# Layer-one hub loop: earlier start of the first neighbour gathers, later key building for round 0, more selection jobs per trip

A Trainium2 kernel in Tile, reviewed for correctness before it was run.

## The reference

~~~python
import numpy as np
import jax
import jax.numpy as jnp
def _softmax(x, axis=-1):
    return jax.nn.softmax(x, axis=axis)
def _gelu(x):
    return jax.nn.gelu(x, approximate=True)
def _silu(x):
    return jax.nn.silu(x)
def _sigmoid(x):
    return jax.nn.sigmoid(x)
def _layernorm(x, axis=-1, eps=1e-5):
    m = jnp.mean(x, axis=axis, keepdims=True)
    v = jnp.var(x, axis=axis, keepdims=True)
    return (x - m) / jnp.sqrt(v + eps)
def _scatter_add(tgt, idx, src, axis=0):
    return tgt.at[idx].add(src)
def _segment_sum(src, seg, n):
    return jax.ops.segment_sum(src, seg, n)
kernel_name = 'mk_adj_resnorm_d1_adj_64_67bb22'
def setup_inputs(seed: int = 0):
    np.random.seed(seed)
    _w = jnp.asarray
    def _rec_inputs():
        import jax
        import jax.numpy as jnp
        _gk = jax.random.key(seed)
        x = -0.000929 + 1 * jax.random.normal(jax.random.fold_in(_gk, 1), (8, 2048, 64), jnp.float32)
        _w = (1.0 + jnp.arange(2048, dtype=jnp.float32)) ** -0.5
        _w = _w / _w.mean()
        _pij = jnp.clip(0.00390625 * _w[:, None] * _w[None, :], 0.0, 1.0)
        _a = jax.random.uniform(jax.random.fold_in(_gk, 2), (2048, 2048)) < _pij
        adj = _a.astype(jnp.int32)
        return x, adj
    x, adj = _rec_inputs()
    def _L0_gnn_setup():
        import jax, jax.numpy as jnp
        import numpy as np
        NEG = -1e+16
        LN_EPS = 1e-05
        def _gat_layer(h, mask, b):
            scores = jnp.einsum('...nd,...md->...nm', h, h)
            scores = jnp.where(mask, scores, NEG)
            attn = jax.nn.softmax(scores, axis=-1)
            return jnp.einsum('...nm,...md->...nd', attn, h) + b
        key = jax.random.key(seed)
        ks = jax.random.split(key, 6)
        B, N, C, H, D = (8, 2048, 64, 4, 64)
        x = jax.random.normal(ks[0], (B, N, C), dtype=jnp.float32)
        graph = jax.random.randint(ks[1], (N, N), 0, 2, dtype=jnp.int32)
        bnd_h = float(np.sqrt(6.0 / (C + D)))
        Wh = jax.random.uniform(ks[2], (H, D, C), jnp.float32, -bnd_h, bnd_h)
        bh = jnp.zeros((H, D), jnp.float32)
        bnd_o = float(np.sqrt(6.0 / (H * D + D)))
        Wo = jax.random.uniform(ks[3], (D, H * D), jnp.float32, -bnd_o, bnd_o)
        bo = jnp.zeros((D,), jnp.float32)
        gamma = jnp.ones((D,), jnp.float32)
        beta = jnp.zeros((D,), jnp.float32)
        return {'x': x, 'graph': graph, 'Wh': Wh, 'bh': bh, 'Wo': Wo, 'bo': bo, 'gamma': gamma, 'beta': beta}
    _L0_gnn_all = _L0_gnn_setup()
    _L0_gnn_in = {k: v for k, v in _L0_gnn_all.items() if k in ('Wh', 'bh', 'Wo', 'bo', 'gamma', 'beta', )}
    del _L0_gnn_all
    return {
        "x": x,
        "adj": adj,
        "L0_gnn_Wh": _L0_gnn_in["Wh"],
        "L0_gnn_bh": _L0_gnn_in["bh"],
        "L0_gnn_Wo": _L0_gnn_in["Wo"],
        "L0_gnn_bo": _L0_gnn_in["bo"],
        "L0_gnn_gamma": _L0_gnn_in["gamma"],
        "L0_gnn_beta": _L0_gnn_in["beta"],
    }
def reference(x, adj, L0_gnn_Wh, L0_gnn_bh, L0_gnn_Wo, L0_gnn_bo, L0_gnn_gamma, L0_gnn_beta):
    import jax
    import jax.numpy as jnp
    def _L0_gnn_ref(x, graph, Wh, bh, Wo, bo, gamma, beta):
        import jax, jax.numpy as jnp
        import numpy as np
        NEG = -1e+16
        LN_EPS = 1e-05
        def _gat_layer(h, mask, b):
            scores = jnp.einsum('...nd,...md->...nm', h, h)
            scores = jnp.where(mask, scores, NEG)
            attn = jax.nn.softmax(scores, axis=-1)
            return jnp.einsum('...nm,...md->...nd', attn, h) + b
        B, N, C = x.shape
        H, D, _ = Wh.shape
        mask = graph + jnp.eye(N, dtype=graph.dtype) > 0
        h = jnp.einsum('bnc,hdc->bhnd', x, Wh)
        out_h = _gat_layer(h, mask[None, None], bh[None, :, None, :])
        cat = jnp.transpose(out_h, (0, 2, 1, 3)).reshape(B, N, H * D)
        z = jax.nn.leaky_relu(cat, negative_slope=0.2)
        h2 = jnp.einsum('bnk,dk->bnd', z, Wo)
        out2 = _gat_layer(h2, mask[None], bo)
        z2 = jax.nn.leaky_relu(out2, negative_slope=0.2)
        mu = jnp.mean(z2, axis=-1, keepdims=True)
        var = jnp.mean(jnp.square(z2 - mu), axis=-1, keepdims=True)
        out = (z2 - mu) * jax.lax.rsqrt(var + LN_EPS) * gamma + beta
        return out
    x = _layernorm(x + _L0_gnn_ref(x, adj, L0_gnn_Wh, L0_gnn_bh, L0_gnn_Wo, L0_gnn_bo, L0_gnn_gamma, L0_gnn_beta), axis=-1)
    return x
~~~

## The kernel before

This version passed the check below.

Parts that the change does not touch are left out, as marked.

~~~python
from contextlib import ExitStack
import math
import concourse.bass as bass
import concourse.tile as tile
from concourse import mybir
from concourse.masks import make_identity
from concourse._compat import with_exitstack
F32 = mybir.dt.float32
I32 = mybir.dt.int32
BF16 = mybir.dt.bfloat16
U8 = mybir.dt.uint8
U16 = mybir.dt.uint16
AF = mybir.ActivationFunctionType
OP = mybir.AluOpType
AX = mybir.AxisListType
NEG = -1e16
EPS = 1e-5
SLOPE = 0.2
FMAX = 3.4028234663852886e38
HUB = 60
BASE = 59
SET = 13
ROT = 72
SHIFT1 = 78.0
SHIFT2 = 62.0
LOG_TOP = 83.0
LOG_LOW = -63.0
@with_exitstack
def general_kernel(ctx: ExitStack, tc: tile.TileContext, x, adj, Wh, bh, Wo, bo, gamma, beta, out):
    nc = tc.nc
    B, N, C = x.shape
    H, D, _ = Wh.shape
    P = 128
    NB = N // P
    GI = 2
    GR = GI * P
    NG = NB // GI
    HP = H // 2
    HALF = N // 2
    const = ctx.enter_context(tc.tile_pool(name="const", bufs=1))
    big = ctx.enter_context(tc.tile_pool(name="big", bufs=1))
    epool = ctx.enter_context(tc.tile_pool(name="epool", bufs=4 * GI))
    work = ctx.enter_context(tc.tile_pool(name="work", bufs=1))
    small = ctx.enter_context(tc.tile_pool(name="small", bufs=8))
    psum = ctx.enter_context(tc.tile_pool(name="psum", bufs=2, space=bass.MemoryType.PSUM))
    def slot(dtype, name):
        return epool.tile([P, N], dtype, tag="e", name=name)
    def bank(name):
        return psum.tile([P, 512], F32, tag="t", name=name)
# ... lines 50 to 56 left out
    ident = const.tile([P, P], F32, name="ident")
    make_identity(nc, ident)
    whT = const.tile([P, H * D], F32, name="whT")
    woT = const.tile([P, HP, D], F32, name="woT")
    bh2 = const.tile([P, HP], F32, name="bh2")
    bo2 = const.tile([P, 1], F32, name="bo2")
    gam = const.tile([P, D], F32, name="gam")
    bet = const.tile([P, D], F32, name="bet")
    mhalf = const.tile([P, 2 * GI], F32, name="mhalf")
# ... lines 66 to 72 left out
    def transpose_x(bp, st):
        xT[bp] = big.tile([P, N], F32, tag="xT", name=f"xT{bp}", bufs=2)
# ... lines 75 to 99 left out
    hNs = [big.tile([P, NB, 3, D], F32, name=f"hN{k}") for k in range(2)]
    h2N = big.tile([P, NB, 3, D], F32, name="h2N")
    h2T = big.tile([P, N], F32, name="h2T")
# ... lines 103 to 105 left out
    def load_mask(r):
# ... lines 107 to 110 left out
        bias[r] = const.tile([P, N], BF16, name=f"bias{r}")
        nc.gpsimd.tensor_scalar(bias[r], st, 0.0, NEG, OP.is_le, OP.mult)
    class Unit:
# ... lines 114 to 117 left out
        def prepare(self):
            if self.second:
                self.hT, self.hN = h2T, h2N
                return
            if self.bp not in xT:
                transpose_x(self.bp, x0)
            n, rows = self.n, slice(self.b2 * C, (self.b2 + 1) * C)
            w = whT[rows, self.hp * P:(self.hp + 1) * P]
            xt = xT[self.bp]
            self.hT = big.tile([P, N], F32, tag="hT", name=f"hT{n}")
# ... lines 128 to 131 left out
            self.hN = hNs[n % 2]
            for c in range(NB // 4):
                p = bank(f"pn{n}_{c}")
                for k in range(4):
# ... lines 136 to 141 left out
        def scores(self, g, step):
# ... lines 143 to 145 left out
            if half == 0:
                if r not in bias:
                    load_mask(r)
                for j in range(2):
                    self.E[g, i, j] = (slot(F32, f"e{n}_{g}_{i}_{j}"),
                                       small.tile([P, 2], F32, tag="mx", name=f"mx{n}_{g}_{i}_{j}"))
            ps = [psum.tile([P, HALF], F32, tag="s", name=f"s{n}_{g}_{step}_{j}") for j in range(2)]
# ... lines 153 to 167 left out
        def values(self, g, between):
            n = self.n
            O = [psum.tile([P, GR], F32, tag=f"o{j}", name=f"o{n}_{g}_{j}", bufs=1) for j in range(2)]
            def turned(m):
# ... lines 172 to 176 left out
                t = work.tile([P, 512], F32, tag="et", name=f"et{n}_{g}_{m}", bufs=2)
# ... lines 178 to 182 left out
            t = None
            for m in range(NB):
                if m % 4 == 0:
                    between(m // 4)
                if t is None:
                    t = turned(m)
                ahead = turned(m + 1) if m + 1 < NB else None
                for j in range(2):
                    nc.tensor.matmul(O[j], self.hN[:, m, j:j + 2, :].rearrange("p a d -> p (a d)"),
                                     t[:, j * GR:(j + 1) * GR], start=(m == 0), stop=(m == NB - 1))
                t = ahead
            for i in range(GI):
# ... lines 195 to 197 left out
            rz = work.tile([P, GR], F32, tag="rz", name=f"rz{n}_{g}")
            z = work.tile([P, GR], F32, tag="z", name=f"z{n}_{g}")
# ... lines 200 to 224 left out
        def finish(self, g, z):
# ... lines 226 to 232 left out
            y = work.tile([P, K, D], F32, tag="y", name=f"y{n}_{g}", bufs=2)
            def norm(src, tag):
                st = small.tile([P, 4, K], F32, tag="st", name=f"st{n}_{g}_{tag}", bufs=2)
                sq = work.tile([P, K, D], F32, tag="rz", name=f"sq{n}_{g}_{tag}")
# ... lines 237 to 260 left out
    todo = [(u, g) for u in units for g in range(NG)]
    started = False
    rest = None
    xst = None
    for k, (u, g) in enumerate(todo):
        if not started:
            if rest is not None:
                rest()
                rest = None
# ... lines 270 to 273 left out
        v, gv = todo[k + 1] if k + 1 < len(todo) else (None, 0)
        started = v is not None and not (v.second and gv == 0)
        if started and gv == 0:
            v.prepare()
# ... lines 278 to 282 left out
        def between(s):
            nonlocal rest
            if started:
                v.scores(gv, s)
            if s == 1 and rest is not None:
                rest()
                rest = None
# ... lines 290 to 292 left out
def fast_kernel(ctx: ExitStack, tc: tile.TileContext, x, adj, Wh, bh, Wo, bo, gamma, beta, out, flag):
    nc = tc.nc
    B, N, C = x.shape
    H, D, _ = Wh.shape
    P = 128
    NB = N // P
    Q = B // 2
    HP = H // 2
    K1 = D + 1
    PW = 2 * K1
    ROW = Q * PW
    PO = 2 * (D + 1)
    NS = (N - BASE) // SET
    NG = (NS + 1) // 2
    M = SET * H
    GM = 2 * Q * SET
    SEG, KEEP = 8, 32
    S10 = 9
    FIRST = 6 * S10
    NR = (NS + FIRST - 1) // FIRST
    HALFN = N // 2
    NHB = (NS + S10 - 1) // S10
    assert NS * SET == N - BASE and HUB % 4 == 0 and BASE <= HUB <= 64 and NS % S10 == 0 and (NS - ROT) % S10 == 0
    def firsts(s0, n):
        while n > 0:
# ... lines 318 to 331 left out
    const = ctx.enter_context(tc.tile_pool(name="const", bufs=1))
    dram = ctx.enter_context(tc.tile_pool(name="scratch", bufs=1, space=bass.MemoryType.DRAM))
    stage = ExitStack()
    early = stage.enter_context(tc.tile_pool(name="early", bufs=1))
    ROWS = 10
    rowp = stage.enter_context(tc.tile_pool(name="rowp", bufs=ROWS))
    work = stage.enter_context(tc.tile_pool(name="work", bufs=2))
    begin = ExitStack()
    psum = begin.enter_context(tc.tile_pool(name="psum", bufs=2, space=bass.MemoryType.PSUM))
    def two(name, tag="s", **kw):
        return psum.tile([P, 2, 512], F32, tag=tag, name=name, **kw)
    def half(k):
        return slice(k * 64, (k + 1) * 64)
    def rows_tile(name):
        return rowp.tile([P, Q, PW], F32, tag="rows", name=name)
# ... lines 347 to 349 left out
    ident = const.tile([P, P], F32, name="ident")
    make_identity(nc, ident)
    identb = const.tile([P, P], BF16, name="identb")
    nc.vector.tensor_copy(identb, ident)
    share = [const.tile([P, n], F32, name=f"share{k}") for k, n in enumerate([HALFN, HALFN, HALFN, 512, 512, 2 * 488])]
    wnat = share[3][:, :H * C].rearrange("p (h c) -> p h c", h=H)
    whT = early.tile([P, H * D], F32, name="whT")
    gram = early.tile([P, H, P], F32, name="gram")
    wos = share[3][:D, H * C:H * C + H * D]
    woT = early.tile([P, HP, D], F32, name="woT")
    bhp = early.tile([P, HP], F32, name="bhp")
    bob = early.tile([P, 2, D], F32, name="bob")
    gam = const.tile([P, D], F32, name="gam")
    bet = const.tile([P, D], F32, name="bet")
    table1 = dram.tile([N, ROW], F32, name="table1")
    table2 = dram.tile([N, ROW], F32, name="table2")
    NV = (NS + 7) // 8
    rall = const.tile([P, NG + 2, 8], F32, name="rall")
    rall2 = const.tile([P, NV + 1, 8], F32, name="rall2")
    xT = early.tile([P, Q, N], F32, name="xT")
    own = const.tile([P, Q, NS * SET], F32, name="own")
    ownh = const.tile([P, 2, 2 * HUB], F32, name="ownh")
    keysi = const.tile([P, NS], I32, name="keysi")
    index = const.tile([P, NS], I32, name="index")
    mask = const.tile([P, NS, M], U8, name="mask")
    maskh = const.tile([P, NB, HUB * H], U8, name="maskh")
    maskt = const.tile([P, NHB, HUB], U8, name="maskt")
    es = [early.tile([P, 964], F32, name=f"e{k}") for k in range(2)]
    rowts = [early.tile([P, PW], F32, name=f"rowt{k}") for k in range(4)]
    over = const.tile([P, 12], F32, name="over")
    shifts = const.tile([P, 4], F32, name="shifts")
    ones = const.tile([P, 1], F32, name="ones")
    bits = const.tile([P, SET], I32, name="bits")
    xrow = {}
    def start_x(i):
        t = xrow[i] = rows_tile(f"x{i}")
        nc.vector.memset(t[:, :, 0:PW:PW - 1], 1.0)
    def load_x(i):
# ... lines 388 to 395 left out
    def save_x(i):
        nc.sync.dma_start(out=table1[i * P:(i + 1) * P, :], in_=xrow[i].rearrange("n q c -> n (q c)"))
    NCH = HALFN
    in_round = [min(FIRST, NS - FIRST * r) for r in range(NR)]
# ... lines 400 to 403 left out
    hubraw = [early.tile([HUB, NCH], I32, tag="raw", name=f"hubraw{k}", bufs=3) for k in range(2)]
# ... lines 405 to 422 left out
    powers = early.tile([120, P], BF16, name="powers")
    number = share[2].bitcast(BF16).rearrange("p (h c) -> p h c", h=2)
    adds = early.tile([P, 32], BF16, name="adds")
    def make_powers():
# ... lines 427 to 432 left out
        count = held["count"] = work.tile([P, 2, 512], F32, tag="xTg", name="count", bufs=3).rearrange("p a b -> p (a b)").bitcast(I32)
# ... lines 434 to 448 left out
    def weights():
        pw = two("pw")
        for h in range(H):
            for r in range(2):
# ... lines 453 to 460 left out
    def more_weights():
        po = two("po")
        for hp in range(HP):
            nc.tensor.matmul(po[:, 0, hp * D:(hp + 1) * D], wos[:, hp * P:(hp + 1) * P], ident[:D, :D], start=True, stop=True)
# ... lines 465 to 468 left out
    def leaky(cat, n, name):
        z = work.tile([P, HP, 2, n], F32, tag="z", name=name, bufs=3)
# ... lines 471 to 486 left out
    HW = HUB * H
    HV = HW // 4
# ... lines 489 to 497 left out
    def hub_mask(k):
        pm = two(f"pm{k}")[:, 0, :8 * HUB]
        for m in range(8):
            nc.tensor.matmul(pm[:, m * HUB:(m + 1) * HUB], hubm[:, (8 * k + m) * P:(8 * k + m + 1) * P],
# ... lines 502 to 510 left out
    def hub_mask_sets(b0):
        pm = two(f"pms{b0}")[:, 0, :]
        n = min(8, NHB - b0)
        for b in range(b0, b0 + n):
# ... lines 515 to 520 left out
    def hub_columns():
        py = two("pyh")
        for t in range(2):
            for h in range(H):
# ... lines 525 to 528 left out
    def turn_x(i):
        tp = two(f"px{i}")
        turn(tp[:, 0, :], xrow[i])
        nc.scalar.copy(xT[:, :, i * P:(i + 1) * P], tp[:, 0, :].rearrange("c (q n) -> c q n", q=Q))
    def hub_scores(i, lower):
        sps = [two(f"sh{i}_{t}") for t in range(2)]
        for sp in [sp for sp, low in zip(sps, lower) if low]:
            for p in range(2):
                nc.tensor.matmul(sp[:, p, :2 * HW], hubm[:, i * P:(i + 1) * P], lows.rearrange("p k n h -> p (k n h)"),
                                 start=True, stop=False, skip_group_check=True)
        for t, (sp, low) in enumerate(zip(sps, lower)):
            for k in range(2):
                for p in range(2):
                    for r in range(2):
                        nc.tensor.matmul(sp[half(r), p, k * HW:(k + 1) * HW],
                                         xT[half(p), 2 * t + k, i * P + r * 64:i * P + (r + 1) * 64],
                                         yh[half(p), t, k * HW:(k + 1) * HW], start=not low, stop=True, skip_group_check=low)
        return sps
    def hub_lift(i, t, sp, lower):
# ... lines 548 to 556 left out
    def hub_values(i, t):
        for v in range(2):
            for k in range(2):
                for p in range(2):
                    for u in range(2):
                        c0 = (2 * p + k) * HW + (2 * v + u) * HV
                        nc.tensor.matmul(hubo[t][half(u), v, k * PO + p * K1:k * PO + (p + 1) * K1], hub_es[i % 2][t][:, c0:c0 + 64],
                                         xrow[i][:, 2 * t + k, sums(p)], start=(i == 0 and k == 0 and p == 0),
                                         stop=(i == NB - 1), skip_group_check=True)
    def hub_end(t):
        op = hubo[t][:, :, :2 * PO].rearrange("a v (k c) -> a v k c", k=2)
# ... lines 568 to 574 left out
    HN = 2 * HUB
    FREE = 2 * GM
# ... lines 577 to 620 left out
    def load_adj(r, t, m):
# ... lines 622 to 624 left out
        raw = early.tile([120, NCH], I32, tag="raw", name=f"raw{r}_{t}_{m}", bufs=3)
# ... lines 626 to 628 left out
        if m == 0:
            ahead[r, t] = early.tile([120, 2, HALFN + 80], BF16, tag="a", name=f"a{r}_{t}", bufs=5)
# ... lines 631 to 634 left out
        if m == 1:
# ... lines 636 to 638 left out
            for h in range(2):
# ... lines 640 to 646 left out
                c = (n0 + f - h) // 2
                assert c + w <= NS
                ones_at(a[:np_, h, :7 * NS].rearrange("p (k c) -> p k c", c=NS)[:, 1:, c:c + w], [[-2 * ns, 6], [-2, w]], -2 * ns - f)
                n0 = BASE + NS + s0
# ... lines 651 to 656 left out
    def keep_keys(dst, pk, copy):
        w = HALFN // (SEG // 2)
        copy(dst.rearrange("p (j q) -> p j q", q=w), pk.rearrange("p b c -> p (b c)").rearrange("p (q j) -> p j q", q=w))
    def make_keys(r, t3, new):
        n = in_round[r]
        groups = [(t, min(S10, n - S10 * t)) for t in range(3 * t3, min(3 * t3 + 3, (n + S10 - 1) // S10))]
        pk = new(f"pk{r}_{t3}")
        for b in range(2):
            for i, (t, ns) in enumerate(groups):
                for h in range(2):
                    c = (2 * t3 + h) * 32
                    nc.tensor.matmul(pk[c:c + 32, b, :], powers_of(ns, t % 3), ahead[r, t][:ns * SET, h, b * 512:(b + 1) * 512],
                                     start=(i == 0), stop=False, tile_position=(0, c))
            for h in range(2):
                c = (2 * t3 + h) * 32
                nc.tensor.matmul(pk[c:c + 32, b, :], adds, number[:, h, b * 512:(b + 1) * 512],
                                 start=False, stop=True, tile_position=(0, c))
        part = slice(2 * t3 * 32, (2 * t3 + 2) * 32)
        keep_keys(keys[r % 2][part, :], pk[part], nc.vector.tensor_copy if r == 0 else nc.scalar.copy)
    def pick(r):
# ... lines 677 to 679 left out
        def top(src, dst, last):
            def job():
                nc.vector.max(out=dst, in_=src)
                if not last:
                    nc.vector.match_replace(out=src, in_to_replace=dst, in_values=src, imm_value=-1.0)
            return job
        for j in range(ns):
            for i in range(KEEP // 8):
# ... lines 688 to 700 left out
        def slots():
            nc.vector.tensor_copy(over[:, 2 * r + 1:2 * r + 2], best[:, P - 1:P])
            pb = two(f"pb{r}")[:, 0, :] if r == 0 else bank[0]
            nc.tensor.transpose(pb[:, :P], best, ident)
            for c, a, n in runs:
                nc.vector.tensor_copy(keysi[:, a:a + n], pb[:, c:c + n])
            t = work.tile([P, 14, SET], I32, tag="member", name=f"spare{r}").rearrange("p s k -> p (s k)")
            nc.vector.tensor_scalar(index[:, s0:s0 + n_r], keysi[:, s0:s0 + n_r], N - 1, None, OP.bitwise_and)
            nc.vector.tensor_scalar(t[:, :n_r], keysi[:, s0:s0 + n_r], float(N), float(N), OP.is_lt, OP.mult)
            nc.vector.tensor_tensor(index[:, s0:s0 + n_r], index[:, s0:s0 + n_r], t[:, :n_r], OP.add)
        slots.turns = True
        todo.append(slots)
        def members(a, b):
            def job():
                w = b - a
                t = work.tile([P, 14, SET], I32, tag="member", name=f"member{a}")
                nc.vector.tensor_tensor(t[:, :w], keysi[:, a:b].unsqueeze(2).to_broadcast([P, w, SET]),
                                        bits.unsqueeze(1).to_broadcast([P, w, SET]), OP.bitwise_and)
                nc.vector.tensor_scalar(mask[:, a:b, :].rearrange("p s (k h) -> p (s k) h", h=H),
                                        t[:, :w].rearrange("p s k -> p (s k)").unsqueeze(2).to_broadcast([P, w * SET, H]),
                                        0.0, 255.0, OP.is_equal, OP.mult)
            return job
        for a in range(s0, s0 + n_r, 14):
            todo.append(members(a, min(a + 14, s0 + n_r)))
# ... lines 725 to 727 left out
    LEAD = 9
    RING = 4 * LEAD
    def place(s):
        return (s + 1) % NS
    def pair(s):
        return 0 if s == NS - 1 else (s + 2) // 2
    def gather(table, s, layer, new):
        t = rows[layer, s] = new(f"g{layer}_{s}")
        if layer == 1:
            s = set0(s // 2) + s % 2
        bound = {} if layer == 2 and place(s) < RING else dict(bounds_check=N - 1, oob_is_err=False)
        nc.gpsimd.indirect_dma_start(out=t.rearrange("n q c -> n (q c)"), out_offset=None, in_=table,
                                     in_offset=bass.IndirectOffsetOnAxis(ap=index[:, s:s + 1], axis=0), **bound)
    def own_rows(m):
        s0, w = quad(m)
        t = held["x", m] = work.tile([P, 2 * GM], F32, tag="xo", name=f"xo{m}", bufs=2)
# ... lines 744 to 749 left out
    def keep_columns(g, cat):
        n = quad(g // 2)[1] * Q * SET
        if g % 2 == 0:
            held["y", g // 2] = work.tile([P, 2 * GM, H], F32, tag="yg", name=f"y{g // 2}", bufs=2)
# ... lines 754 to 772 left out
    OQ = 256
    RC = 64 + M
# ... lines 775 to 783 left out
    def invert(g, op):
        v = op.rearrange("a j (k c) -> a (j k) c", k=2)[:, :, :2 * (D + 2)].rearrange("a w (s c) -> a w s c", s=2)
        osb = held["o", g] = work.tile([P, 4, 2, D], F32, tag="osb", name=f"osb{g}")
# ... lines 787 to 796 left out
    def keep_values(g, op):
        ot = held["ot", g] = work.tile([P, H, GM], F32, tag="ot", name=f"otb{g}")
# ... lines 799 to 807 left out
                dst = ph[half(p), :].rearrange("k (w s n) -> k s w n", w=4, s=2)
                nc.tensor.matmul(dst, woT[:, hp, :], src, start=(hp == 0), stop=(hp == HP - 1))
    def keep_own(g, ph):
        t = held["own", g] = work.tile([P, GM], F32, tag="own", name=f"own{g}")
        nc.vector.tensor_copy(t, ph)
        nc.gpsimd.tensor_copy(own[:, :, set0(g) * SET:(set0(g) + 2) * SET].rearrange("c q (j n) -> c j q n", j=2),
                              t.rearrange("c (j q n) -> c j q n", j=2, q=Q))
    def second_rows(g, pr):
        nc.tensor.transpose(pr, held.pop(("own", g)), ident)
    def keep_rows(g, pr):
        r = rowts[g % 4]
        nc.vector.tensor_tensor(r[:GM, 1:1 + P], pr, bob[:GM].rearrange("n p d -> n (p d)"), OP.add)
        dst = table2[BASE:, :].rearrange("(n s) (q c) -> s q n c", s=NS, q=Q)
        for j in range(2):
            (nc.scalar if j and g >= NG - 2 else nc.sync).dma_start(out=dst[set0(g) + j], in_=r[j * Q * SET:(j + 1) * Q * SET])
    xbs = [early.tile([P, 8, D], F32, name="xb"), share[5][:, :8 * D].rearrange("p (b d) -> p b d", b=8)]
    table3 = dram.tile([NV + 1, P, 8 * D], F32, name="table3")
    def nodes(v, ap, tile):
        four = tile.rearrange("(t n) b d -> n t b d", n=32)
        for a in range(2):
            s = 8 * v + 4 * a
            w = min(4, NS - s)
            if w <= 0:
                continue
            for t in range(4):
                p0 = t * 32 + a * SET
                rest = ap[2 * (t % 2) + t // 2::4, BASE:, :].rearrange("f (k s) c -> k f s c", s=NS)[1:, :, s:s + w, :]
                yield (tile[p0 + 1:p0 + SET].rearrange("p (f w) c -> p f (w c)", f=2)[:, :, :w * D],
                       rest.rearrange("k f s c -> k f (s c)"))
            for s1, node, n in firsts(s, w):
                for t in range(2):
                    k0 = s1 - s
                    yield (four[a * SET][2 * t:2 * t + 2].rearrange("u (f w) c -> u f (w c)", f=2)[:, :, k0 * D:(k0 + n) * D],
                           ap.rearrange("(f u v) n c -> v u f (n c)", f=2, u=2)[t, :, :, node * D:(node + n) * D])
    def load_own(v):
        t = xbs[v % len(xbs)]
        if v == NV:
            for p in range(2):
                nc.sync.dma_start(out=t[p * 64:p * 64 + HUB, :Q], in_=x[p::2, :HUB, :].rearrange("q n c -> n q c"))
            return
        for dst, src in nodes(v, x, t):
            nc.sync.dma_start(out=dst, in_=src)
    def add_beta(v):
        t = xbs[v % len(xbs)]
        nc.vector.tensor_tensor(t, t, bet.unsqueeze(1).to_broadcast([P, 8, D]), OP.add)
        nc.sync.dma_start(out=table3[v], in_=t.rearrange("p b d -> p (b d)"))
    todo = {}
    def more(n):
        for _ in range(n):
            if pieces:
                load_adj(*pieces.pop(0))
    make_powers()
    nc.gpsimd.memset(over, 0.0)
    nc.gpsimd.memset(cand, 0.0)
    make_lows()
    more(2)
    turn_x(0)
    weights()
    hub_links()
    hub_columns()
    load_x(2)
    load_x(3)
    picks = []
    def some(n):
        for _ in range(n):
            if picks:
                picks.pop(0)()
    def turns():
        return bool(picks) and getattr(picks[0], "turns", False)
    hub_es = [es, [work.tile([P, 2, 512], F32, tag="xTg", name=f"eh{k}", bufs=3).rearrange("p a b -> p (a b)") for k in range(2)]]
    for e in es + hub_es[1]:
        nc.vector.memset(e[:, 4 * HW:964], 1.0)
    saved = 0
    LOOK = 5
    hubo += [two(f"oh{t}", "o") for t in range(2)]
    for i in range(NB):
        if ROWS <= i + 4 < NB:
            start_x(i + 4)
        if i + 4 < NB:
            load_x(i + 4)
        if i == NB - 1:
            assert not any(getattr(job, "turns", False) for job in picks)
            for g in range(LOOK - 2):
                for j in range(2):
                    gather(table1, 2 * g + j, 1, rows_tile)
                if g == 0:
                    own_rows(0)
                    own_rows(1)
        more(2 if i < 5 or i == NB - 1 else 1)
        for _ in range(0 if i < 4 else 1 if i < 9 else 2):
            if saved < min(i + 2, NB):
                save_x(saved)
                saved += 1
        if i == 9:
            load_parameters()
            nc.gpsimd.memset(rall[:, NG:, :], 1.0)
            nc.gpsimd.memset(rall2, 1.0)
            for k in range(SET):
                nc.gpsimd.memset(bits[:, k:k + 1], N << k)
            nc.gpsimd.memset(shifts[:, 2:3], EPS)
            nc.gpsimd.memset(ones, 1.0)
            for t in rowts + xbs[:1]:
                nc.gpsimd.memset(t, 1.0)
        lower = [i < 2 or i > 13 or i > 4 and t == 0 for t in range(2)]
        sp = hub_scores(i, lower)
        for t in range(2):
            hub_lift(i, t, sp[t], lower[t])
            if t == 0 and 9 <= i < 13:
                hub_by_sets(i - 9)
            some(2)
        if i == 0:
            turn_x(1)
            hub_mask(0)
            make_numbers()
        else:
            for t in range(2):
                hub_values(i - 1, t)
        if i == 1:
            hub_mask(1)
        if i + 2 < NB:
            turn_x(i + 2)
        if i == 1:
            more_weights()
        if i in (2, 4):
            make_keys(0, (i - 2) // 2, two)
            if i == 4:
                picks = pick(0)
        if i == 13:
            make_keys(1, 0, two)
        if i in (12, 13, 14):
            hub_mask_sets((i - 12) * 8)
    tp = two("t_0")
    for j in range(2):
        turn(tp[:, j, :], rows[1, j])
    held["T", 1, 0] = work.tile([P, 2, 512], F32, tag="xTg", name="xTg0", bufs=3)
    nc.scalar.copy(held["T", 1, 0], tp)
    for g in range(2):
        cat = two(f"cat_{g}")
        columns(g, cat)
        keep_columns(g, cat)
    for t in range(2):
        hub_values(NB - 1, t)
    assert saved == NB
    rest = [job for job in picks if getattr(job, "later", False)]
    for job in picks:
        if job not in rest:
            job()
    for t in range(2):
        hub_end(t)
    for e in es:
        nc.vector.memset(e[:, 16 * M:16 * M + 64 - M], 1.0)
    begin.close()
    psumk = ctx.enter_context(tc.tile_pool(name="psumk", reuse_waits="tile", bufs=1, space=bass.MemoryType.PSUM))
    bank = [psumk.tile([P, 512], F32, name=f"bank{k}") for k in range(2)]
    begin = ExitStack()
    psum1 = begin.enter_context(tc.tile_pool(name="psum1", reuse_waits="tile", bufs=1, space=bass.MemoryType.PSUM))
    def one(name, tag):
        return psum1.tile([P, 2, 512], F32, tag=tag, name=name)
    def late_two(name):
        return one(name, "S")
    NU = (NS + 3) // 4
    sets = [[NS - 1]] + [list(range(4 * u, 4 * u + 4)) for u in range(NU - 1)]
    assert NS % 8 == 1
    def side(u):
        return (u - 1) % 2 if u else 0
    bd = [t.rearrange("p (k q n) -> p k q n", k=4, q=Q) for t in (share[2][:, :512], share[2][:, 512:], share[4])]
    es2 = [t.rearrange("p (b k n) -> p b k n", b=2 * Q, k=4) for t in share[:2]]
    esh = [share[5][:, k * 488:(k + 1) * 488] for k in range(2)]
    ownb = share[3][:, :Q * 2 * HUB].rearrange("c (q p n) -> c q p n", q=Q, p=2)
    linked = maskh[:, 1:10, :].rearrange("p m n -> p (m n)")[:, :NS * SET].rearrange("p (s k) -> p s k", k=SET)
    def spread_own(u):
        w = len(sets[u])
        for p in range(2):
            src = own[half(p), :, sets[u][0] * SET:(sets[u][0] + w) * SET]
            nc.scalar.copy(bd[u % 3][half(p), :w, :, 16 * p:16 * p + SET], src.rearrange("c q (k n) -> c k q n", k=w))
    def clear_own():
        nc.vector.memset(ownb, 0.0)
        for p in range(2):
            nc.vector.tensor_copy(ownb[half(p), :, p, :], ownh[half(p)].rearrange("c t (k n) -> c (t k) n", k=2))
    def clear_ends():
        nc.vector.memset(es2[0][:, :, :, 2 * SET:], 1.0)
        nc.vector.memset(es2[0][:, :, :1, SET:2 * SET], 1.0)
    def link():
        for k in (slice(0, RING - 1), slice(NS - 1, NS)):
            nc.vector.tensor_scalar(index[:, k], index[:, k], N - 1, None, OP.bitwise_and)
        nc.vector.tensor_scalar(linked, mask.rearrange("p s (k h) -> p s k h", h=H)[:, :, :, 0], 0.0, None, OP.is_equal)
    W2 = D + 2
    hub_order = [NHB] + list(range(NHB))
    oh2 = bank[1]
    def hub_block(k, t):
        b = hub_order[k]
        rows["h", k] = t
        n = BASE if b == NHB else hub_sets(b)[1] * SET
        s0 = b * S10
        src = table2[:BASE, :] if b == NHB else table2[BASE:, :].rearrange("(k s) c -> s k c", s=NS)[s0:s0 + n // SET]
        nc.sync.dma_start(out=t.rearrange("n q c -> n (q c)")[:n], in_=src)
    def hub_scores2(k, sp):
        b = hub_order[k]
        n = BASE if b == NHB else hub_sets(b)[1] * SET
        held["sh", k] = sp
        for q in range(Q):
            if b == NHB:
                keys = ownh[:, q // 2, q % 2 * HUB:q % 2 * HUB + n]
            else:
                keys = own[:, q, b * S10 * SET:b * S10 * SET + n]
            nc.tensor.matmul(sp[:n, q * 2 * HUB:(q + 1) * 2 * HUB], keys, ownb[:, q, :, :].rearrange("c p n -> c (p n)"),
# ... lines 1014 to 1044 left out
    ahead_of_second = ([clear_own] + [lambda t=t: nc.vector.memset(t, 0.0) for t in bd + es2] + [clear_ends, link] +
                       [lambda u=u: spread_own(u) for u in range(1, 3)] + [clear_esh])
    picks = rest
    ready, done = FIRST, FIRST
    todo3 = [(1, 1, 1), (10, 2, 0), (14, 2, 1)]
    nc.gpsimd.memset(rowh, 1.0)
    for i in range(-3, NG + 3):
# ... lines 1052 to 1066 left out
        if 0 < i + 2 < NG:
            t = held["T", 1, i + 2] = work.tile([P, 2, 512], F32, tag="xTg", name=f"xTg{i + 2}", bufs=3)
# ... lines 1069 to 1072 left out
        if 0 <= i < NG:
            op = one(f"o{i}", "O")
            values(i, op)
            invert(i, op)
        if 0 <= i + LOOK < NG and i > -3:
            for j in range(2):
                gather(table1, 2 * (i + LOOK) + j, 1, rows_tile)
        if NG - LOOK <= i < NG - 1:
            for j in range(2):
                k = 2 * (i - NG + LOOK) + j
                hub_block(k, rows_tile(f"gh{k}"))
        if i + 6 < NG and i % 2 == 0 and i >= -2:
            own_rows((i + 6) // 2)
        if i == 20:
            nc.gpsimd.memset(xbs[1], 1.0)
# ... lines 1088 to 1093 left out
        if i >= 0:
            if turns():
                some(1)
            more(1)
            if todo3 and i == todo3[0][0]:
                r = todo3.pop(0)[1:]
                make_keys(*r, late_two)
                if r == (1, 1):
                    picks += pick(1)
                    done = 2 * FIRST
            if not picks:
                ready = done
            if not picks and not todo3 and done < NS:
                picks = pick(2)
                done = NS
            assert i + 1 + LOOK >= NG or set0(i + 1 + LOOK) + 1 < ready
        if 0 <= i - 2 < NG:
            second_maps(i - 2, ph)
# ... lines 1112 to 1136 left out
        for _ in range((2 if i < 22 or i % 2 else 1) if i >= 0 else 0):
            if not turns():
                some(1)
        if 0 < i + 3 < NG:
            turn(bank[0], rows[1, 2 * (i + 3)])
# ... lines 1142 to 1148 left out
    for k in range(3, 9):
        hub_step(k, one(f"sh{k}", "OSC"[k % 3])[:, 0, :])
    assert not picks and not pieces and not todo3 and done == NS and not ahead_of_second
    begin.close()
    stage.close()
    late = ctx.enter_context(tc.tile_pool(name="late", reuse_waits="tile", bufs=2))
    psum2 = ctx.enter_context(tc.tile_pool(name="psum2", reuse_waits="tile", bufs=1, space=bass.MemoryType.PSUM))
    def bank2(name, tag, bufs=1):
        return psum2.tile([P, 2, 512], F32, tag=tag, name=name, bufs=bufs)
    xts = [late.tile([P, 2, 512], F32, name=f"xts{k}", bufs=1) for k in range(4)]
    hrows = [late.tile([P, Q, PW], F32, name=f"hrows{k}", bufs=1) for k in range(6)]
    rowt2 = [late.tile([P, Q, PW], F32, name=f"rows2_{k}", bufs=1) for k in range(RING)]
    turned_e = psum2.tile([P, 512], F32, name="turned_e", bufs=1)
    def bank1(name):
        return psum2.tile([P, 512], F32, tag="T", name=name, bufs=3)
    def rows2(name):
        return rowt2[place(int(name[3:])) % RING]
    def gathers(u):
        for s in sets[u]:
            gather(table2, s, 2, rows2)
    for k in range(6):
        hub_block(8 + k, hrows[k])
    for u in range(LEAD):
        gathers(u)
    def scores2(u):
# ... lines 1174 to 1180 left out
        e = held["E", u] = late.tile([P, 4, P], F32, tag="eT", name=f"eT{u}", bufs=2)
# ... lines 1182 to 1208 left out
    def norm(name, i, vals, dens, nb, store, beside=False):
        y = late.tile([P, 8, D], F32, tag="y", name=f"y_{name}", bufs=6)[:, :nb]
        st = late.tile([P, 2, 8], F32, tag="st", name=f"st_{name}", bufs=6)[:, :, :nb]
        xr = late.tile([P, 8, D], F32, tag="xr", name=f"xr_{name}", bufs=3)
# ... lines 1213 to 1230 left out
        def mean(k):
            def job():
                nc.vector.tensor_reduce(st[:, k, :], y, AX.X, OP.add)
            return job
        def centre(k):
            def square():
                sqs[k] = late.tile([P, 8, D], F32, tag="sq", name=f"sq{k}_{name}", bufs=4)[:, :nb]
                nc.scalar.square(flat(sqs[k]), flat(y))
            def job():
                nc.vector.scalar_tensor_tensor(y, col(st[:, k, :]), -1.0 / D, y, OP.mult, OP.add)
                acts.append(square)
            return job
        def var(k):
            def root():
# ... lines 1245 to 1250 left out
            def job():
                roots[k] = late.tile([P, 8], F32, tag="var", name=f"var{k}_{name}", bufs=6)[:, :nb]
                nc.vector.tensor_reduce(roots[k], sqs.pop(k), AX.X, OP.add)
                acts.append(root)
            return job
        def scale(k):
            if not beside:
                nc.vector.tensor_tensor(y, y, col(roots[k]), OP.mult)
        def again():
# ... lines 1260 to 1289 left out
    def work_on(u, t):
        for job in jobs.pop((u, t), ()):
            job()
    def turn2(u, part):
        for s in part:
# ... lines 1295 to 1299 left out
    tot = late.tile([P, 8], F32, name="tot", bufs=1)
# ... lines 1301 to 1309 left out
    def in_limits():
# ... lines 1311 to 1313 left out
        fl = late.tile([1, 1], I32, name="fl", bufs=1)
# ... lines 1315 to 1318 left out
    for u in range(-3, NU + 6):
        if 0 <= u < NU:
# ... lines 1321 to 1328 left out
            if a == 1 or u == 0:
                parts = norm_sets((u - 1) // 2 if u else NV - 1, op)
                for job in parts[0][0]:
                    job()
                spread(u + 1, parts[1:], False)
        if u == NU - 1:
            range_of(1, rall2)
# ... lines 1336 to 1365 left out
        if u == -2:
            range_of(0, rall)
            lists_fit()
    assert not jobs and not acts
def gat_kernel(tc: tile.TileContext, x, adj, Wh, bh, Wo, bo, gamma, beta, out):
    nc = tc.nc
    with tc.tile_pool(name="flags", bufs=1, space=bass.MemoryType.DRAM) as pool:
        flag = pool.tile([1, 1], I32, name="flag")
# ... lines 1374 to 1378 left out
_INS = ["x", "adj", "L0_gnn_Wh", "L0_gnn_bh", "L0_gnn_Wo", "L0_gnn_bo", "L0_gnn_gamma", "L0_gnn_beta"]
_OUTS = [((8, 2048, 64), "float32")]
def kernel(**inputs):
# ... lines 1382 to 1385 left out
    from concourse.bass_utils import run_bass_kernel_spmd as _run
    nc = _bacc.Bacc("TRN2", target_bir_lowering=False, num_devices=1)
    arrays, args = {}, []
    for name in _INS:
        a = _np.ascontiguousarray(inputs[name])
        arrays[f"in_{name}_dram"] = a
        args.append(nc.dram_tensor(f"in_{name}_dram", a.shape, _mybir.dt.from_np(a.dtype), kind="ExternalInput").ap())
    for i, (shape, dtype) in enumerate(_OUTS):
        dt = _mybir.dt.from_np(_np.dtype(dtype))
        args.append(nc.dram_tensor(f"out_{i}_dram", shape, dt, kind="ExternalOutput").ap())
# ... lines 1396 to 1401 left out
~~~

## The change

The change shortens the hand-over from the hub loop to the first-layer loop. It issues the gathers for sets 0 and 1 and the first two `own_rows` one trip earlier, at `i == NB - 2`, and leaves sets 2 to 5 at `i == NB - 1`. The second half of the round-0 keys is built at trip 5 instead of 4. Five selection jobs now run per trip instead of four, so that the indices are ready in time.

~~~diff
--- before.py
+++ after.py
@@ -884,16 +884,17 @@
         if ROWS <= i + 4 < NB:
             start_x(i + 4)
         if i + 4 < NB:
             load_x(i + 4)
+        if i == NB - 2:
+            assert not any(getattr(job, "turns", False) for job in picks)
+            for j in range(2):
+                gather(table1, j, 1, rows_tile)
+            own_rows(0)
+            own_rows(1)
         if i == NB - 1:
-            assert not any(getattr(job, "turns", False) for job in picks)
-            for g in range(LOOK - 2):
-                for j in range(2):
-                    gather(table1, 2 * g + j, 1, rows_tile)
-                if g == 0:
-                    own_rows(0)
-                    own_rows(1)
+            for s in range(2, 2 * (LOOK - 2)):
+                gather(table1, s, 1, rows_tile)
         more(2 if i < 5 or i == NB - 1 else 1)
         for _ in range(0 if i < 4 else 1 if i < 9 else 2):
             if saved < min(i + 2, NB):
                 save_x(saved)
@@ -913,9 +914,9 @@
         for t in range(2):
             hub_lift(i, t, sp[t], lower[t])
             if t == 0 and 9 <= i < 13:
                 hub_by_sets(i - 9)
-            some(2)
+            some(2 + t)
         if i == 0:
             turn_x(1)
             hub_mask(0)
             make_numbers()
@@ -927,11 +928,11 @@
         if i + 2 < NB:
             turn_x(i + 2)
         if i == 1:
             more_weights()
-        if i in (2, 4):
-            make_keys(0, (i - 2) // 2, two)
-            if i == 4:
+        if i in (2, 5):
+            make_keys(0, (i - 2) // 3, two)
+            if i == 5:
                 picks = pick(0)
         if i == 13:
             make_keys(1, 0, two)
         if i in (12, 13, 14):
~~~

## The check

The check is the build for the chip, then a run in the instruction-level simulator with its race detector on. The run must end, and the outputs must be finite and agree with the reference within bounds. The ways it can end:

A. it passes
B. a data race: two accesses to the same memory (SBUF, PSUM or DRAM) that nothing orders, a PSUM bank conflict among them
C. a semaphore race: a wait that different increments can meet, or an increment or clear that is not ordered with a wait and can change what the wait sees
D. deadlock or hang: instructions wait on each other for ever, whether the build finds the cycle, the simulator stops, or the run times out
E. NaN or inf turns up in an output or on the way
F. wrong values: finite, but they differ from the reference by more than the check allows
G. a read of memory that was never written or still holds another tile's data, or an access out of bounds
H. the build refuses the kernel: no space, an operand or instruction that the hardware rules do not allow, or a check of the builder such as low-precision accumulation
I. the chip stops the program with an error

## The review, before the run

**Order of `table1` writes and gathers (least trusted).** `save_x(b)` is the only writer of `table1[b*P:(b+1)*P]`, and the loop shown is the only place that calls it. The gathers read the whole table through `in_=table`, at rows named by `index`. Tile derives the dependencies from the order in which the code issues accesses. A gather therefore waits for saves already issued, and a save issued later waits for the gather.

The save count with NB = 16, from `range(0 if i < 4 else 1 if i < 9 else 2)` and `saved < min(i + 2, NB)`:
- i = 4 to 8: one each, so `saved` = 5.
- i = 9, 10, 11, 12, 13: two each, giving 7, 9, 11, 13, 15.
- i = 14: `save_x(15)`, so `saved` = 16.

The old gathers stood at i = 15, before that trip's save loop, but all 16 blocks had been issued. The new gathers stand at i = 14, also before the save loop, when `saved` is 15. Rows 1920 to 2047 of the scratch table have no write before `gather(table1, 0, ...)` and `gather(table1, 1, ...)`. The later save is ordered behind the read as a write-after-read, so timing cannot repair it. `assert saved == NB` comes after the loop and does not see this.

**Whether the lists name those rows.** With weights proportional to (1+j)^-0.5 normalised to mean 1, block 15 has total weight about 66. The 13 nodes of an early set have total weight about 12. Expected links into block 15 are 0.0039 × 12 × 66, about 3 per set and 6 for both. The chance of none is well under one percent. The bounds check skips only empty entries, which were raised by N, and rows 1920 to 2047 are in range.

**Consequence.** The simulator holds NaN in those scratch rows. They enter `rows[1, 0]` and `rows[1, 1]`, then the transposes and the value matmuls, where a zero weight does not cancel a NaN. The first wrong event is the gather's read of unwritten DRAM. If the tool reports only non-finite values, the same fault appears as NaN. The range flag might send the run to `general_kernel`, but only if nothing stops it earlier.

**Index readiness: safe.** Picks used to start after trip 4 and ran 4 jobs over trips 5 to 14, which is 40 jobs before the assert. They now start after trip 5 and run 2 + 3 jobs over trips 6 to 13, again 40. The moved `turns` assert sees the same progress, and `index[:, 0:2]` has been issued by then.

**Adjacency slots: safe as far as shown.** Tag `a` has five buffers. Building round-0 part 1 at trip 5 leaves groups 3, 4 and 5 of round 0 live, plus probably the first tile of round 1, which is four. Part 0 is still consumed at trip 2. `keys[0]` is complete before `pick(0)`.

**Row slots: safe.** At trip 14, x13 to x15 and two gathers are live. At trip 15 about two x tiles and six gathers are live, out of `ROWS = 10`. The order of first writes does not form a cycle.

**`own_rows`: probably safe.** Tag `xo` has two buffers for m = 0 and 1. The last nodes of these sets are near 1902, below block 15. `turn_x(15)` was already issued at trip 13, should the copy use `xT`.

**PSUM: safe.** `make_keys` takes the same rotating `two` tile, one trip later, with no new bank.

**Sets 2 to 5: safe.** They are gathered at trip 15, after `save_x(15)`. `range(2, 2 * (LOOK - 2))` gives 2 to 5, so the list of gathers is unchanged.

**Races: unlikely.** Gather and late save are ordered by the tracked tile, but in the wrong direction for the data.

Chances: A 5, B 4, C 1, D 2, E 37, F 3, G 46, H 2, I 0.

Forecast: G

## The result

The version produced NaN or inf.

~~~text
NonfiniteError: table1_98 has 1560 nan elements, 2.7777777777777777% of the runs that the gather moves
~~~

## The repair

A later version passed the same check. Against the failing version:

~~~diff
--- before.py
+++ after.py
@@ -889,20 +889,20 @@
             assert not any(getattr(job, "turns", False) for job in picks)
             for j in range(2):
                 gather(table1, j, 1, rows_tile)
             own_rows(0)
             own_rows(1)
         if i == NB - 1:
             for s in range(2, 2 * (LOOK - 2)):
                 gather(table1, s, 1, rows_tile)
         more(2 if i < 5 or i == NB - 1 else 1)
-        for _ in range(0 if i < 4 else 1 if i < 9 else 2):
-            if saved < min(i + 2, NB):
+        for _ in range(0 if i < 4 else 1 if i < 8 else 2):
+            if saved < min(i + (2 if i < 12 else 3), NB):
                 save_x(saved)
                 saved += 1
         if i == 9:
             load_parameters()
             nc.gpsimd.memset(rall[:, NG:, :], 1.0)
             nc.gpsimd.memset(rall2, 1.0)
             for k in range(SET):
                 nc.gpsimd.memset(bits[:, k:k + 1], N << k)
             nc.gpsimd.memset(shifts[:, 2:3], EPS)
~~~

## Why

The fault is a read placed, in code order, before the last write of its source. At trip `i == NB - 2` the change issues `gather(table1, j, 1, rows_tile)` for sets 0 and 1. In the code shown, the rows of `table1` are written only by `save_x`, 128 rows per call, and the save loop stands lower in the same trip.

With NB = 16, the failing version counts its saves by `range(0 if i < 4 else 1 if i < 9 else 2)` and `saved < min(i + 2, NB)`:
- Trips 4 to 8 save one block each, so `saved` is 5.
- Trips 9 to 13 save two each, giving 7, 9, 11, 13 and 15.
- Trip 14 saves block 15, but only after the two gathers.

So rows 1920 to 2047 have no write issued before those gathers. Tile orders conflicting accesses to one tile by the order in which the code issues them. The gathers wait for `save_x(0)` to `save_x(14)`, and `save_x(15)` becomes a later write that must wait for the gathers. In the version before, the first gathers stood at trip 15, when all sixteen saves had been issued.

The tool's numbers fit. `ROW = Q * PW` is 4 × 130 = 520 elements, so 1560 nan elements are exactly three whole rows. Three rows are 2.777…% of 108 runs. That leaves 20 of 128 partitions, which the bounds check presumably skipped as empty list entries. The simulator fills memory that was never written with NaN, and whole NaN rows of `table1` are what an unsaved block gives. Three is also about what the link weights predict for block 15 in one set of 13 nodes.

The repair changes two lines of the save schedule. Two saves per trip now begin at trip 8, and from trip 12 the limit is `i + 3`:
- Trips 4 to 7 bring `saved` to 4.
- Trips 8 to 12 bring it to 6, 8, 10, 12 and 14.
- Trip 13 has the limit 16 and brings it to 16.

All of `table1` has then been issued before trip 14, and each gather waits for all of it. Both lines are needed. With the earlier start alone, the limit of 15 at trip 13 stops at 15. With the wider limit alone, the count at trip 13 is still 15.

The wider limit stays inside what has been loaded. `load_x(i + 4)` issues block 15 at trip 11, and `save_x(15)` now comes at trip 13. This cures the fault and does not silence a check: the gathered rows are now the saved ones.

The gather lines stay as they were in the failing version. The move of `make_keys` to trip 5 and `some(2 + t)` are untouched by the repair and did not cause the message. Placing the two gathers below the save loop of trip 14 should also work (not run).

The message does not say which of the two gathers failed, nor the row numbers. It also does not show whether the NaN would have reached `out` or been discarded through the range flag.

## On a chip

Harm is likely on a chip too. By the code order the gather runs before `save_x(15)` is allowed to write, so any listed row of block 15 would carry whatever the scratch DRAM held, and the layer-one values of those sets could be wrong without an error. This rests on the code; nothing shown says what that memory contains on a chip.

## The review in hindsight

The review found the cause and chose another letter. The deciding step was the count of saves per trip, ending in "The new gathers stand at i = 14, also before the save loop, when `saved` is 15." It also saw why scheduling could not help, since the later save is ordered behind the read, and its estimate of about three links per set matches the three NaN rows reported.

The sentence "The first wrong event is the gather's read of unwritten DRAM." is right about the event. The letter went wrong in the step from there to G, which assumed the tool would report the read as a read of unwritten memory. The simulator represents such memory as NaN, and here the message came as a `NonfiniteError` on the runs that the gather moves. The review had written the alternative in the next sentence, "If the tool reports only non-finite values, the same fault appears as NaN", and gave E 37 against 46 for G.

It also followed the NaN into transposes and value matmuls. The message names `table1_98` at the gather, so no later instruction was needed for the report.

## What to carry to other kernels

When a read is hoisted to an earlier loop trip, count how many of its source's writes have been issued above the new position, trip by trip, and include the order of statements within the trip. Tile keeps conflicting accesses to one tile in the order in which the code issues them, so a write to the same rows placed after the read waits for it and cannot fill it. For an indirect gather the whole table is the source, and one unsaved block is enough if any list names it. A final assert on the number of writes does not say whether they came before the read.
